# A change to a kernel

A Trainium2 kernel in Tile for eight cores. Each change is traced through the code before it is run; then its result is given, and at the end why.

## The inputs

From the reference program:

~~~python
kernel_name = 'mk_xattn_seq_d2_seqx_r8_ee323d'
~~~

The reference program's inputs, by name, type and shape, before any split over the cores:

~~~text
x: bfloat16 [16, 56, 128]
ctx_768: bfloat16 [16, 1500, 96]
L0_xattn_w_qkv: bfloat16 [128, 384]
L0_xattn_b_qkv: bfloat16 [384]
L0_xattn_w_so: bfloat16 [128, 128]
L0_xattn_b_so: bfloat16 [128]
L0_xattn_w_q: bfloat16 [128, 128]
L0_xattn_b_q: bfloat16 [128]
L0_xattn_w_k: bfloat16 [96, 128]
L0_xattn_b_k: bfloat16 [128]
L0_xattn_w_v: bfloat16 [96, 128]
L0_xattn_b_v: bfloat16 [128]
L0_xattn_w_co: bfloat16 [128, 128]
L0_xattn_b_co: bfloat16 [128]
L0_xattn_w1: bfloat16 [128, 512]
L0_xattn_b1: bfloat16 [512]
L0_xattn_w2: bfloat16 [512, 512]
L0_xattn_b2: bfloat16 [512]
L0_xattn_w3: bfloat16 [512, 128]
L0_xattn_b3: bfloat16 [128]
L0_xattn_ln_g: bfloat16 [128]
L0_xattn_ln_b: bfloat16 [128]
L1_xattn_Wq: bfloat16 [128, 1024]
L1_xattn_Wk: bfloat16 [96, 1024]
L1_xattn_Wv: bfloat16 [96, 1024]
L1_xattn_Wo: bfloat16 [1024, 128]
L1_xattn_bo: bfloat16 [128]
L1_xattn_gamma: bfloat16 [128]
L1_xattn_beta: bfloat16 [128]
~~~

## The kernel

This version passes the check below.

~~~python
import numpy as np
import concourse.bass as bass
import concourse.tile as tile
from concourse import mybir
from concourse.masks import make_identity
BF = mybir.dt.bfloat16
F32 = mybir.dt.float32
ALU = mybir.AluOpType
AX = mybir.AxisListType
ACT = mybir.ActivationFunctionType
ET = mybir.EngineType
NT, TK = 12, 125
NQ = 56
EPS = 1e-5
SUM_MIN, SUM_MAX = 1e-25, 1e34
SHIFT1 = 30.0
ALL = slice(0, 128)
def input_shard_spec():
    return {
        "x": (("core_a", "core_b", "hbm"), None, None),
        "ctx_768": (("core_a", "core_b", "hbm"), None, None),
    }
class K:
    pass
def load_all(tc, ins, pool, k):
    nc = tc.nc
    g = lambda n: ins["L0_xattn_" + n]
    h = lambda n: ins["L1_xattn_" + n]
    def t(name, shape, dt=BF):
        tt = pool.tile(shape, dt, name=name)
        setattr(k, name, tt)
        return tt
    def col(v):
        return v[:].rearrange("(p o) -> p o", o=1)
    def bc(v):
        return v[:].rearrange("(o n) -> o n", o=1).to_broadcast((128, 128))
    sp, ac, gp = nc.sync, nc.scalar, nc.gpsimd
    t("xt", [128, 128])
    nc.vector.memset(k.xt[:], 0.0)
    t("junk", [128, 256])
    nc.vector.memset(k.junk[:], 0.0)
    t("ident", [128, 128])
    make_identity(nc, k.ident[:])
    t("wqkv", [128, 384])
    ac.dma_start(out=k.wqkv[:], in_=g("w_qkv")[:])
    for b in range(2):
        sp.dma_start(out=k.xt[64 * b:64 * b + NQ, :], in_=ins["x"][b])
    m = np.zeros((128, 12), np.float32)
    for p in range(128):
        m[p, (p // 8) % 4] = 1.0 / np.sqrt(8.0)
        m[p, 4 + (p // 8) % 8] = 1.0 / np.sqrt(8.0)
    mtab = nc.inline_tensor(m, name="mask_tab")
    t("masks", [128, 12], F32)
    sp.dma_start(out=k.masks[:], in_=mtab[:])
    t("bqkv", [128, 3])
    sp.dma_start(out=k.bqkv[:], in_=g("b_qkv")[:].rearrange("(c p) -> p c", p=128))
    t("ctx", [TK, 2, NT, 97])
    nc.vector.memset(k.ctx[:, :, :, 96:97], 1.0)
    def ldctx(b, eng):
        eng.dma_start(out=k.ctx[:, b, :, 0:96], in_=ins["ctx_768"][b].rearrange("(p t) c -> p t c", t=NT))
    ldctx(0, sp)
    t("wk", [96, 128])
    sp.dma_start(out=k.wk[:], in_=g("w_k")[:])
    t("cols", [128, 7])
    cs = [g("ln_g"), g("ln_b"), g("b_q"), g("b_k"), g("b_v"), h("gamma"), h("beta")]
    order = [3, 0, 1, 2, 4, 5, 6]
    sp.dma_start(out=k.cols[:, 3:4], in_=col(cs[3]))
    t("wv", [96, 128])
    sp.dma_start(out=k.wv[:], in_=g("w_v")[:])
    t("wso", [128, 128])
    sp.dma_start(out=k.wso[:], in_=g("w_so")[:])
    for i in order[1:4]:
        sp.dma_start(out=k.cols[:, i:i + 1], in_=col(cs[i]))
    t("wq", [128, 128])
    sp.dma_start(out=k.wq[:], in_=g("w_q")[:])
    t("bso_bc", [128, 128])
    gp.dma_start(out=k.bso_bc[:], in_=bc(g("b_so")))
    for n, v in (("lng_bc", g("ln_g")), ("lnb_bc", g("ln_b")), ("bco_bc", g("b_co"))):
        t(n, [128, 128])
        gp.dma_start(out=getattr(k, n)[:], in_=bc(v))
    t("Wq", [128, 1024])
    sp.dma_start(out=k.Wq[:], in_=h("Wq")[:])
    t("Wk", [96, 1024])
    sp.dma_start(out=k.Wk[:], in_=h("Wk")[:])
    ldctx(1, sp)
    t("wco", [128, 128])
    sp.dma_start(out=k.wco[:], in_=g("w_co")[:])
    for i in order[4:]:
        sp.dma_start(out=k.cols[:, i:i + 1], in_=col(cs[i]))
    t("w1", [128, 512])
    sp.dma_start(out=k.w1[:], in_=g("w1")[:])
    t("b12", [128, 2, 4])
    sp.dma_start(out=k.b12[:, 0, :], in_=g("b1")[:].rearrange("(p c) -> p c", c=4))
    sp.dma_start(out=k.b12[:, 1, :], in_=g("b2")[:].rearrange("(p c) -> p c", c=4))
    t("w2", [128, 4, 512])
    sp.dma_start(out=k.w2[:], in_=g("w2")[:].rearrange("(p c) n -> p c n", c=4))
    t("w3", [128, 4, 128])
    sp.dma_start(out=k.w3[:], in_=g("w3")[:].rearrange("(p c) n -> p c n", c=4))
    t("Wv", [96, 1024])
    sp.dma_start(out=k.Wv[:], in_=h("Wv")[:])
    t("Wo", [64, 16, 128])
    sp.dma_start(out=k.Wo[:], in_=h("Wo")[:].rearrange("(h d) n -> d h n", d=64))
    for n, v in (("b3_bc", g("b3")), ("bo_bc", h("bo"))):
        t(n, [128, 128])
        sp.dma_start(out=getattr(k, n)[:], in_=bc(v))
def init(tc, pool, k):
    nc = tc.nc
    gp, dv = nc.gpsimd, nc.vector
    def z(eng, name, shape, dt=BF, val=0.0):
        tt = pool.tile(shape, dt, name=name)
        setattr(k, name, tt)
        eng.memset(tt[:], val)
        return tt
    z(dv, "va", [128, 16, 18])
    for b in range(2):
        dv.memset(k.va[64 * b:64 * b + NQ, :, 9 * b + 8:9 * b + 9], 1.0)
    z(dv, "saT", [128, 2, 64])
    z(dv, "half", [128, 1], F32, -0.5)
    z(dv, "one", [128, 1], F32, 1.0)
    for b in range(2):
        tt = pool.tile([97, 896], BF, name="qp%d" % b)
        setattr(k, "qp%d" % b, tt)
        gp.memset(tt[96:97, :], -SHIFT1)
    k.flag = pool.tile([1, 1], mybir.dt.int32, name="flag")
    z(dv, "recs", [128, 64], F32, 1.0)
    z(dv, "qb0", [128, 16, NQ])
    z(dv, "qb1", [128, 16, NQ])
    k.mine = pool.tile([128, 128], BF, name="mine")
    k.vx = pool.tile([TK, 2, NT, 8, 17], BF, name="vx")
    gp.memset(k.vx[:, 0, :, :, 16:17], 1.0)
    k.P0 = []
    for i in range(4):
        tt = pool.tile([128, 16, 64], BF, name="P0_%d" % i)
        gp.memset(tt[:, :, NQ:64], 1.0)
        k.P0.append(tt)
    k.P1 = [pool.tile([128, 896], BF, name="P1_%d" % i) for i in range(4)]
    gp.memset(k.vx[:, 1, :, :, 16:17], 1.0)
    for b in range(2):
        z(gp, "TT%d" % b, [128, 2, 128])
        z(gp, "n2_%d" % b, [128, 128])
        z(gp, "x2T%d" % b, [128, 128])
        z(gp, "n4_%d" % b, [128, 128])
        z(gp, "h2T%d" % b, [128, 4, 128])
def init_late(tc, pool, k):
    nc = tc.nc
    gp, dv = nc.gpsimd, nc.vector
    k.par = pool.tile([128, 2], F32, name="par")
    mv = k.masks[:, 4:12].rearrange("p (c a) -> p a c", a=2)
    for i in range(2):
        dv.tensor_reduce(out=k.par[:, i:i + 1], in_=mv[:, i:i + 1, :], axis=AX.XY, op=ALU.add)
    dv.tensor_scalar(out=k.par[:], in0=k.par[:], scalar1=float(np.sqrt(8.0)), scalar2=None, op0=ALU.mult)
    k.wcop = pool.tile([128, 2, 128], BF, name="wcop")
    for par in range(2):
        gp.tensor_scalar(out=k.wcop[:, par, :], in0=k.wco[:], scalar1=k.par[:, par:par + 1], scalar2=None,
                         op0=ALU.mult)
    st = pool.tile([128, 6], F32, name="lnb_st")
    dv.bn_stats(out=st[:], in_=k.lnb_bc[:])
    k.lnb_mv = pool.tile([128, 2], F32, name="lnb_mv")
    dv.bn_aggr(out=k.lnb_mv[:], in_=st[:])
    k.lnb_c = pool.tile([128, 128], F32, name="lnb_c")
    gp.tensor_scalar(out=k.lnb_c[:], in0=k.lnb_bc[:], scalar1=k.lnb_mv[:, 0:1], scalar2=2.0 / 128,
                     op0=ALU.subtract, op1=ALU.mult)
    k.lnb_ve = pool.tile([128, 1], F32, name="lnb_ve")
    gp.tensor_scalar(out=k.lnb_ve[:], in0=k.lnb_mv[:, 1:2], scalar1=EPS, scalar2=None, op0=ALU.add)
    k.UT = pool.tile([96, 16, 2, 64], BF, name="UT")
    gp.memset(k.UT[:, :, :, NQ:64], 0.0)
    k.x3b = pool.tile([128, 128], F32, name="x3b")
    gp.memset(k.x3b[:], 0.0)
def moments(tc, P, src, sl, nm):
    nc = tc.nc
    st = P.w.tile([128, 6], F32, name="st" + nm)
    nc.vector.bn_stats(out=st[sl, :], in_=src)
    mv = P.w.tile([128, 2], F32, name="mv" + nm)
    nc.vector.bn_aggr(out=mv[sl, :], in_=st[sl, :])
    return mv
def stats(tc, P, k, src, sl, nm):
    nc = tc.nc
    mv = moments(tc, P, src, sl, nm)
    ve = P.w.tile([128, 1], F32, name="ve" + nm)
    nc.gpsimd.tensor_scalar(out=ve[sl, :], in0=mv[sl, 1:2], scalar1=EPS, scalar2=None, op0=ALU.add)
    rs = P.w.tile([128, 1], F32, name="rs" + nm)
    nc.gpsimd.tensor_tensor(out=rs[sl, :], in0=ve[sl, :], in1=k.half[sl, :], op=ALU.pow)
    return mv, rs
def normed(tc, dst, src, mv, rs, sl):
    tc.nc.vector.tensor_scalar(out=dst[sl, :], in0=src, scalar1=mv[sl, 0:1], scalar2=rs[sl, 0:1],
                               op0=ALU.subtract, op1=ALU.mult)
def evac(nc, act, out, in_):
    if act:
        nc.scalar.copy(out=out, in_=in_)
    else:
        nc.vector.tensor_copy(out=out, in_=in_)
def bank(P, where, dt=F32):
    n = 512 if dt == F32 else 1024
    if where == "s":
        t = P.sc.tile([128, 2, n], dt, name="scps")
        return t[:, 0, :]
    if where == "m":
        return P.m.tile([128, n], dt, name="mps")[:]
    return P.acc.tile([128, n], dt, name="accps" + where)[:]
def prep_ctxT(tc, P, k, b, where, act):
    nc = tc.nc
    for t0 in (0, 6):
        ps = bank(P, where[t0 // 6], BF)
        for i in range(6):
            nc.tensor.transpose(out=ps[0:97, i * 128:i * 128 + TK], in_=k.ctx[:, b, t0 + i, :],
                                identity=k.ident[0:TK, 0:TK])
        evac(nc, act, k.ctxT[:, b, t0:t0 + 6, :],
             ps[0:97, 0:768].rearrange("p (t x) -> p t x", x=128)[:, :, 0:TK])
        yield
def prep_k(tc, P, k, b, where, act):
    nc = tc.nc
    for i in range(3):
        ps = bank(P, where[i])
        nc.tensor.matmul(out=ps[:, 0:500], lhsT=k.wk[:],
                         rhs=k.ctxT[0:96, b, 4 * i:4 * i + 4, :].rearrange("p t n -> p (t n)"), start=True, stop=True)
        dst = k.kcT[:, b, 4 * i:4 * i + 4, :].rearrange("p t n -> p (t n)")
        if act:
            nc.scalar.activation(out=dst, in_=ps[:, 0:500], func=ACT.Identity, bias=k.cols32[:, 0:1])
        else:
            nc.vector.tensor_scalar(out=dst, in0=ps[:, 0:500], scalar1=k.cols[:, 3:4], scalar2=None, op0=ALU.add)
        yield
def prep_v(tc, P, k, b, where, act):
    nc = tc.nc
    for i in range(3):
        ps = bank(P, where[i])
        for j in range(4):
            nc.tensor.matmul(out=ps[0:TK, j * 128:(j + 1) * 128], lhsT=k.ctxT[0:96, b, 4 * i + j, :], rhs=k.wv[:],
                             start=(j == 0), stop=True, skip_group_check=True)
        evac(nc, act[i], k.vx[:, b, 4 * i:4 * i + 4, :, 0:16],
             ps[0:TK, :].rearrange("p (t c e) -> p t c e", t=4, c=8))
        yield
def prep_G1(tc, P, k, pool):
    nc = tc.nc
    WqT = pool.tile([128, 8, 128], BF, name="WqT")
    WkT = pool.tile([128, 8, 96], BF, name="WkT")
    ps = bank(P, "1", BF)
    for j in range(8):
        nc.tensor.transpose(out=ps[:, j * 128:(j + 1) * 128], in_=k.Wq[:, j * 128:(j + 1) * 128], identity=k.ident[:])
    nc.vector.tensor_copy(out=WqT[:].rearrange("p j n -> p (j n)"), in_=ps[:])
    yield
    ps = bank(P, "1", BF)
    for j in range(8):
        nc.tensor.transpose(out=ps[:, j * 128:j * 128 + 96], in_=k.Wk[:, j * 128:(j + 1) * 128],
                            identity=k.ident[0:96, 0:96])
    nc.vector.tensor_copy(out=WkT[:], in_=ps[:].rearrange("p (j n) -> p j n", n=128)[:, :, 0:96])
    yield
    k.G1 = pool.tile([128, 2, 8, 96], BF, name="G1")
    for half in range(2):
        pp = [bank(P, "m") for _ in range(2)]
        for jj in range(4):
            j = half * 4 + jj
            for par in range(2):
                nc.tensor.matmul(out=pp[par][:, jj * 96:(jj + 1) * 96], lhsT=WqT[64 * par:64 * par + 64, j, :],
                                 rhs=WkT[64 * par:64 * par + 64, j, :], start=(jj == 0), stop=True,
                                 skip_group_check=True)
        for par in range(2):
            nc.vector.tensor_copy(out=k.G1[:, par, half * 4:half * 4 + 4, :].rearrange("p j n -> p (j n)"),
                                  in_=pp[par][:, 0:384])
        yield
def warm(tc, P, k, n):
    ps = bank(P, "s")
    for _ in range(n):
        tc.nc.tensor.matmul(out=ps[:, 0:256], lhsT=k.junk[:, 0:128], rhs=k.junk[:], start=True, stop=True)
def prep_M1(tc, P, k, pool):
    nc = tc.nc
    WvT = pool.tile([64, 16, 96], BF, name="WvT")
    for half in range(2):
        ps = P.m.tile([128, 1024], BF, name="mps")
        for hh in range(8):
            h = half * 8 + hh
            nc.tensor.transpose(out=ps[0:64, hh * 128:hh * 128 + 96], in_=k.Wv[:, h * 64:(h + 1) * 64],
                                identity=k.ident[0:96, 0:96])
        nc.scalar.copy(out=WvT[:, half * 8:half * 8 + 8, :],
                       in_=ps[0:64, :].rearrange("p (j n) -> p j n", n=128)[:, :, 0:96])
        yield
    k.M1 = pool.tile([96, 16, 128], BF, name="M1")
    for q in range(4):
        ps = P.m.tile([128, 512], F32, name="mps")
        for hh in range(4):
            h = q * 4 + hh
            nc.tensor.matmul(out=ps[0:96, hh * 128:(hh + 1) * 128], lhsT=WvT[:, h, :], rhs=k.Wo[:, h, :],
                             start=(hh == 0), stop=True, skip_group_check=True)
        nc.scalar.mul(out=k.M1[:, q * 4:q * 4 + 4, :].rearrange("p j n -> p (j n)"), in_=ps[0:96, :], mul=0.125)
        yield
def self_attn(tc, P, k, truemax, bg, first):
    nc = tc.nc
    w, sc, mp = P.w, P.sc, P.m
    def step(site):
        for f in bg.get(site, ()):
            f()
    ps = mp.tile([128, 1024], BF, name="mps")
    nc.tensor.transpose(out=ps[:, 0:128], in_=k.xt[:], identity=k.ident[:])
    step("x")
    xT = w.tile([128, 128], BF, name="xT")
    nc.vector.tensor_copy(out=xT[:], in_=ps[:, 0:128])
    pq = mp.tile([128, 512], F32, name="mps")
    for i in range(2):
        nc.tensor.matmul(out=pq[:, i * 128:(i + 1) * 128], lhsT=k.wqkv[:, i * 128:(i + 1) * 128], rhs=xT[:],
                         start=(i == 0), stop=True, skip_group_check=True)
    pv = mp.tile([128, 512], F32, name="mps")
    nc.tensor.matmul(out=pv[:, 0:128], lhsT=xT[:], rhs=k.wqkv[:, 256:384], start=True, stop=True)
    step("qkv")
    kT = w.tile([128, 128], BF, name="kT")
    nc.vector.tensor_scalar(out=kT[:], in0=pq[:, 128:256], scalar1=k.bqkv[:, 1:2], scalar2=None, op0=ALU.add)
    qbd = w.tile([128, 2, 4, NQ], BF, name="qbd")
    for b in range(2):
        nc.vector.scalar_tensor_tensor(
            out=qbd[:, b], in0=pq[:, 64 * b:64 * b + NQ].unsqueeze(1).to_broadcast((128, 4, NQ)),
            scalar=k.bqkv[:, 0:1], in1=k.masks[:, 0:4].unsqueeze(2).to_broadcast((128, 4, NQ)), op0=ALU.add,
            op1=ALU.mult)
    if first:
        k.first_cols()
    for b in range(2):
        rows = slice(64 * b, 64 * b + NQ)
        nc.vector.tensor_copy(out=k.va[rows, :, 9 * b:9 * b + 8],
                              in_=pv[rows, 0:128].rearrange("p (h d) -> p h d", d=8))
    Pe = w.tile([128, 4, 4, NQ], BF, name="Pe")
    if not truemax:
        for gp in range(2):
            s = sc.tile([128, 2, 512], F32, name="scps")
            for gi in range(2):
                g = gp * 2 + gi
                r = slice(32 * g, 32 * g + 32)
                for b in range(2):
                    nc.tensor.matmul(
                        out=s[64 * b:64 * b + 64, gi, 0:4 * NQ], lhsT=kT[r, 64 * b:64 * b + 64],
                        rhs=qbd[r, b].rearrange("p j q -> p (j q)"), start=True, stop=True)
            nc.scalar.activation(out=Pe[:, 2 * gp:2 * gp + 2, :, :].rearrange("p g j q -> p g (j q)"),
                                 in_=s[:, :, 0:4 * NQ], func=ACT.Exp)
    else:
        nc.vector.memset(Pe[:], 0.0)
        qz = w.tile([128, 2, 4, 64], BF, name="qz")
        nc.vector.memset(qz[:], 0.0)
        nc.vector.tensor_copy(out=qz[:, :, :, 0:NQ], in_=qbd[:])
        for gp in range(2):
            s = sc.tile([128, 2, 512], F32, name="scps")
            for gi in range(2):
                g = gp * 2 + gi
                r = slice(32 * g, 32 * g + 32)
                for b in range(2):
                    for j in range(4):
                        nc.tensor.matmul(out=s[64 * b:64 * b + 64, gi, j * NQ:(j + 1) * NQ],
                                         lhsT=qz[r, b, j, :], rhs=kT[r, 64 * b:64 * b + NQ],
                                         start=(j == 0), stop=True, skip_group_check=True)
            sv = s[:, :, 0:4 * NQ].rearrange("p g (j q) -> p g j q", j=4)
            mx = w.tile([128, 2, 4], F32, name="samx")
            nc.vector.tensor_reduce(out=mx[:], in_=sv, axis=AX.X, op=ALU.max)
            sd = w.tile([128, 2, 4, NQ], F32, name="sasd")
            nc.vector.tensor_tensor(out=sd[:], in0=sv, in1=mx[:].unsqueeze(3).to_broadcast((128, 2, 4, NQ)),
                                    op=ALU.subtract)
            pn = w.tile([128, 2, 4, NQ], BF, name="sapn")
            nc.scalar.activation(out=pn[:], in_=sd[:], func=ACT.Exp)
            pt = mp.tile([128, 1024], BF, name="mps")
            for gi in range(2):
                for j in range(4):
                    for b in range(2):
                        rows = slice(64 * b, 64 * b + NQ)
                        c0 = (gi * 4 + j) * 64
                        nc.tensor.transpose(out=pt[rows, c0:c0 + NQ], in_=pn[rows, gi, j, :],
                                            identity=k.ident[rows, 64 * b:64 * b + NQ])
            for b in range(2):
                rows = slice(64 * b, 64 * b + NQ)
                nc.vector.tensor_copy(out=Pe[rows, 2 * gp:2 * gp + 2, :, :],
                                      in_=pt[rows, 0:512].rearrange("p (g j q) -> p g j q", g=2, j=4)[:, :, :, 0:NQ])
    step("S")
    po = mp.tile([128, 512], F32, name="mps")
    for hh in range(16):
        nc.tensor.matmul(out=po[0:NQ, hh * 18:(hh + 1) * 18], lhsT=Pe[:, hh // 4, hh % 4, :], rhs=k.va[:, hh, :],
                         start=(hh == 0), stop=True, skip_group_check=True)
    pov = po[0:NQ, 0:288].rearrange("p (h b e) -> p h b e", b=2, e=9)
    rec = k.recs[0:NQ, 0:32].rearrange("p (h b) -> p h b", b=2)
    nc.vector.reciprocal(out=rec, in_=pov[:, :, :, 8])
    sa = w.tile([NQ, 2, 16, 8], BF, name="sa")
    nc.vector.tensor_tensor(
        out=sa[:], in0=pov[:, :, :, 0:8].rearrange("p h b d -> p b h d"),
        in1=rec.rearrange("p h b -> p b h").unsqueeze(3).to_broadcast((NQ, 2, 16, 8)), op=ALU.mult)
    step("AV")
    ps = mp.tile([128, 1024], BF, name="mps")
    for b in range(2):
        nc.tensor.transpose(out=ps[:, 64 * b:64 * b + NQ], in_=sa[:, b, :, :].rearrange("p h d -> p (h d)"),
                            identity=k.ident[0:NQ, 0:NQ])
    nc.vector.tensor_scalar(out=k.saT[:, :, 0:NQ], in0=ps[:, 0:128].rearrange("p (b q) -> p b q", b=2)[:, :, 0:NQ],
                            scalar1=k.bqkv[:, 2:3], scalar2=None, op0=ALU.add)
    step("sa")
    po = mp.tile([128, 512], F32, name="mps")
    nc.tensor.matmul(out=po[:, 0:128], lhsT=k.ident[:], rhs=k.xt[:], start=True, stop=False)
    nc.tensor.matmul(out=po[:, 0:128], lhsT=k.ident[:], rhs=k.bso_bc[:], start=False, stop=False)
    nc.tensor.matmul(out=po[:, 0:128], lhsT=k.saT[:].rearrange("p b q -> p (b q)"), rhs=k.wso[:], start=False, stop=True)
    mv, rs = stats(tc, P, k, po[:, 0:128], ALL, "1")
    n1 = w.tile([128, 128], BF, name="n1")
    normed(tc, n1, po[:, 0:128], mv, rs, ALL)
    step("ln")
    ps = mp.tile([128, 1024], BF, name="mps")
    nc.tensor.transpose(out=ps[:, 0:128], in_=n1[:], identity=k.ident[:])
    x1T = w.tile([128, 128], BF, name="x1T")
    nc.vector.tensor_scalar(out=x1T[:], in0=ps[:, 0:128], scalar1=k.cols[:, 0:1], scalar2=k.cols[:, 1:2],
                            op0=ALU.mult, op1=ALU.add)
    step("x1T")
    pq = mp.tile([128, 512], F32, name="mps")
    nc.tensor.matmul(out=pq[:, 0:128], lhsT=k.wq[:], rhs=x1T[:], start=True, stop=True)
    qbs = [k.qb0, k.qb1]
    for b in range(2):
        for hf in range(2):
            r = slice(64 * hf, 64 * hf + 64)
            nc.vector.scalar_tensor_tensor(
                out=qbs[b][r, 8 * hf:8 * hf + 8, :],
                in0=pq[r, 64 * b:64 * b + NQ].unsqueeze(1).to_broadcast((64, 8, NQ)), scalar=k.cols[r, 2:3],
                in1=k.masks[r, 4:12].unsqueeze(2).to_broadcast((64, 8, NQ)), op0=ALU.add, op1=ALU.mult)
    step("pq")
    return x1T, qbs
class Attend0:
    layer = 0
    def __init__(self, tc, P, k, b, qb):
        self.__dict__.update(locals())
    def S(self, t):
        nc, k, b = self.tc.nc, self.k, self.b
        s = self.P.sc.tile([128, 2, 512], F32, name="scps")
        qf = self.qb[:].rearrange("p h q -> p (h q)")
        for hf in range(2):
            nc.tensor.matmul(out=s[0:TK, hf, 0:448], lhsT=k.kcT[:, b, t, :], rhs=qf[:, 448 * hf:448 * hf + 448],
                             start=True, stop=True)
        pt = k.P0[t % 4]
        nc.scalar.activation(out=pt[0:TK, :, 0:NQ].rearrange("p (f h) q -> p f h q", f=2),
                             in_=s[0:TK, :, 0:448].rearrange("p f (h q) -> p f h q", q=NQ), func=ACT.Exp)
    def acc_tiles(self):
        self.acc = [self.P.acc.tile([128, 512], F32, name="accps%d" % i)
                    for i in (range(2) if self.layer else (self.b,))]
    def AV(self, t):
        if t == 0:
            self.acc_tiles()
        for c in range(8):
            self.av(t, c, self.k.P0[t % 4][:, 2 * c:2 * c + 2, :].rearrange("p h q -> p (h q)"))
    def av(self, t, c, lhsT):
        nc, k = self.tc.nc, self.k
        nc.tensor.matmul(out=self.acc[0][:, c * 17:(c + 1) * 17], lhsT=lhsT[0:TK, :], rhs=k.vx[:, self.b, t, c, :],
                         start=(t == 0 and c == 0), stop=(t == NT - 1), skip_group_check=True)
    def slow(self):
        nc, k, w, P, b = self.tc.nc, self.k, self.P.w, self.P, self.b
        qsh = w.tile([128, 16, 64], BF, name="qsh")
        nc.vector.memset(qsh[:], 0.0)
        nc.vector.tensor_copy(out=qsh[:, :, 0:NQ], in_=self.qb[:])
        self.acc_tiles()
        for c in range(8):
            slow_chunk(self, c, lambda c: qsh[:, 2 * c:2 * c + 2, :].rearrange("p h q -> p (h q)"), k.kcT, 128)
    def post(self):
        tc, P, k, b = self.tc, self.P, self.k, self.b
        nc = tc.nc
        w, mp = P.w, P.m
        sl = slice(64 * b, 64 * b + NQ)
        c0 = self.acc[0][:, 0:136].rearrange("p (c e) -> p c e", e=17)
        rec = k.recs[:, 32 + 8 * b:40 + 8 * b]
        nc.vector.reciprocal(out=rec, in_=c0[:, :, 16])
        U = w.tile([128, 8, 16], BF, name="U0")
        nc.vector.tensor_tensor(out=U[:], in0=c0[:, :, 0:16], in1=rec.unsqueeze(2).to_broadcast((128, 8, 16)),
                                op=ALU.mult)
        yield
        yield
        ps = mp.tile([128, 1024], BF, name="mps")
        nc.tensor.transpose(out=ps[:, 0:128], in_=U[:].rearrange("p c e -> p (c e)"), identity=k.ident[:])
        TT = getattr(k, "TT%d" % b)
        nc.vector.tensor_scalar(out=TT[:, :, 64 * b:64 * b + NQ],
                                in0=ps[:, 0:128].rearrange("p (a q) -> p a q", a=2)[:, :, 0:NQ],
                                scalar1=k.cols[:, 4:5], scalar2=None, op0=ALU.add)
        yield
        po = mp.tile([128, 512], F32, name="mps")
        nc.tensor.matmul(out=po[:, 0:128], lhsT=self.x1T[:], rhs=k.ident[:], start=True, stop=False)
        nc.tensor.matmul(out=po[:, 0:128], lhsT=k.ident[:], rhs=k.bco_bc[:], start=False, stop=False)
        for par in range(2):
            nc.tensor.matmul(out=po[:, 0:128], lhsT=TT[:, par, :], rhs=k.wcop[:, par, :], start=False,
                             stop=(par == 1))
        mv, rs = stats(tc, P, k, po[sl, 0:128], sl, "2")
        n2 = getattr(k, "n2_%d" % b)
        normed(tc, n2, po[sl, 0:128], mv, rs, sl)
        for _ in range(5):
            yield
        def tr(n, g, bb, dst):
            ps = mp.tile([128, 1024], BF, name="mps")
            nc.tensor.transpose(out=ps[:, 0:128], in_=n[:], identity=k.ident[:])
            nc.vector.tensor_scalar(out=dst, in0=ps[:, 64 * b:64 * b + NQ], scalar1=k.cols[:, g:g + 1],
                                    scalar2=k.cols[:, bb:bb + 1], op0=ALU.mult, op1=ALU.add)
        x2T = getattr(k, "x2T%d" % b)
        tr(n2, 0, 1, x2T[:, sl])
        yield
        w1v = k.w1[:].rearrange("p (n c) -> p c n", c=4)
        w2v = k.w2[:].rearrange("p a (n c) -> p a c n", c=4)
        def ff(li, mms):
            ph = mp.tile([128, 512], F32, name="mps")
            nc.tensor.matmul(out=ph[:, 0:4 * NQ].rearrange("p (c q) -> p c q", c=4), lhsT=k.ident[:],
                             rhs=k.b12[:, li, :].unsqueeze(2).to_broadcast((128, 4, NQ)), start=True, stop=False,
                             skip_group_check=True)
            for c in range(4):
                mms(ph[:, c * NQ:(c + 1) * NQ], c)
            return ph
        def m1(o, c):
            nc.tensor.matmul(out=o, lhsT=w1v[:, c, :], rhs=x2T[:, sl], start=False, stop=True, skip_group_check=True)
        ph = ff(0, m1)
        h1T = w.tile([128, 4, NQ], BF, name="h1T")
        nc.vector.tensor_scalar(out=h1T[:].rearrange("p c q -> p (c q)"), in0=ph[:, 0:4 * NQ], scalar1=0.0,
                                scalar2=None, op0=ALU.max)
        yield
        def m2(o, c):
            for kc in range(4):
                nc.tensor.matmul(out=o, lhsT=w2v[:, kc, c, :], rhs=h1T[:, kc, :], start=False, stop=(kc == 3),
                                 skip_group_check=True)
        ph = ff(1, m2)
        h2T = getattr(k, "h2T%d" % b)
        nc.vector.tensor_scalar(out=h2T[:, :, 64 * b:64 * b + NQ],
                                in0=ph[:, 0:4 * NQ].rearrange("p (c q) -> p c q", c=4), scalar1=0.0, scalar2=None,
                                op0=ALU.max)
        yield
        po = mp.tile([128, 512], F32, name="mps")
        nc.tensor.matmul(out=po[:, 0:128], lhsT=x2T[:], rhs=k.ident[:], start=True, stop=False)
        nc.tensor.matmul(out=po[:, 0:128], lhsT=k.ident[:], rhs=k.b3_bc[:], start=False, stop=False)
        for kc in range(4):
            nc.tensor.matmul(out=po[:, 0:128], lhsT=h2T[:, kc, :], rhs=k.w3[:, kc, :], start=False, stop=(kc == 3))
        mv, rs = stats(tc, P, k, po[sl, 0:128], sl, "3")
        def f(name, n=1):
            return w.tile([128, n], F32, name=name)
        a, junk, x3 = f("ga", 128), f("gj", 128), f("x3", 128)
        cov, vq, m4, v4, rs4 = f("cov"), f("vq"), f("m4"), f("v4"), f("rs4")
        nc.vector.scalar_tensor_tensor(out=a[sl, :], in0=po[sl, 0:128], scalar=mv[sl, 0:1], in1=k.lng_bc[sl, :],
                                       op0=ALU.subtract, op1=ALU.mult)
        ma = moments(tc, P, a[sl, :], sl, "4")
        nc.vector.scalar_tensor_tensor(out=junk[sl, :], in0=a[sl, :], scalar=1.0, in1=k.lnb_c[sl, :], op0=ALU.mult,
                                       op1=ALU.mult, accum_out=cov[sl, :])
        nc.vector.tensor_scalar(out=vq[sl, :], in0=ma[sl, 1:2], scalar1=rs[sl, :], scalar2=cov[sl, :], op0=ALU.mult,
                                op1=ALU.add)
        nc.vector.tensor_scalar(out=v4[sl, :], in0=vq[sl, :], scalar1=rs[sl, :], scalar2=k.lnb_ve[sl, :],
                                op0=ALU.mult, op1=ALU.add)
        nc.gpsimd.tensor_tensor(out=rs4[sl, :], in0=v4[sl, :], in1=k.half[sl, :], op=ALU.pow)
        nc.vector.scalar_tensor_tensor(out=x3[sl, :], in0=a[sl, :], scalar=rs[sl, 0:1], in1=k.lnb_bc[sl, :],
                                       op0=ALU.mult, op1=ALU.add)
        nc.vector.tensor_scalar(out=m4[sl, :], in0=ma[sl, 0:1], scalar1=rs[sl, :], scalar2=k.lnb_mv[sl, 0:1],
                                op0=ALU.mult, op1=ALU.add)
        n4 = getattr(k, "n4_%d" % b)
        nc.vector.tensor_scalar(out=n4[sl, :], in0=x3[sl, :], scalar1=m4[sl, :], scalar2=rs4[sl, :],
                                op0=ALU.subtract, op1=ALU.mult)
        nc.gpsimd.tensor_tensor(out=k.x3b[sl, :], in0=x3[sl, :], in1=k.bo_bc[sl, :], op=ALU.add)
        for _ in range(8):
            yield
        hT = w.tile([128, NQ], BF, name="hT")
        tr(n4, 5, 6, hT[:])
        yield
        self.qp = getattr(k, "qp%d" % b)
        for hf in range(2):
            ps = mp.tile([128, 512], F32, name="mps")
            for hh in range(8):
                h = hf * 8 + hh
                nc.tensor.matmul(out=ps[0:96, hh * NQ:(hh + 1) * NQ], lhsT=k.G1[:, h % 2, h // 2, :], rhs=hT[:],
                                 start=(hh == 0), stop=True, skip_group_check=True)
            evac(nc, hf, self.qp[0:96, hf * 448:(hf + 1) * 448], ps[0:96, 0:448])
            yield
def slow_chunk(at, c, lhs, kT, kd):
    nc, k, w, P, b = at.tc.nc, at.k, at.P.w, at.P, at.b
    ss = []
    mx = w.tile([128, 3], F32, name="mx")
    for i, nk in enumerate((2, 1)):
        s = P.sc.tile([128, 2, 512], F32, name="scps")
        for u in range(nk):
            t0 = (2 * i + u) * 4
            nc.tensor.matmul(out=s[:, u, 0:500], lhsT=lhs(c), rhs=kT[0:kd, b, t0:t0 + 4, :].rearrange("p t n -> p (t n)"),
                             start=True, stop=True)
        nc.vector.tensor_reduce(out=mx[:, i:i + 1], in_=s[:, 0:nk, 0:500], axis=AX.XY, op=ALU.max)
        ss.append(s)
    nc.vector.tensor_reduce(out=mx[:, 2:3], in_=mx[:, 0:2], axis=AX.X, op=ALU.max, negate=True)
    pn = w.tile([128, 3, 500], BF, name="pn")
    nc.scalar.activation(out=pn[:, 0:2, :], in_=ss[0][:, :, 0:500], func=ACT.Exp, bias=mx[:, 2:3])
    nc.scalar.activation(out=pn[:, 2, :], in_=ss[1][:, 0, 0:500], func=ACT.Exp, bias=mx[:, 2:3])
    pnf = pn[:].rearrange("p a n -> p (a n)")
    for t0 in (0, 6):
        tp = P.m.tile([128, 1024], BF, name="mps")
        for i in range(6):
            t = t0 + i
            nc.tensor.transpose(out=tp[0:TK, i * 128:(i + 1) * 128], in_=pnf[:, t * TK:(t + 1) * TK], identity=k.ident[:])
        pt = w.tile([128, 768], BF, name="pslow")
        nc.vector.tensor_copy(out=pt[0:TK, :], in_=tp[0:TK, 0:768])
        for i in range(6):
            at.av(t0 + i, c, pt[:, i * 128:(i + 1) * 128])
def range_check(tc, P, k):
    nc = tc.nc
    c = P.w.tile([128, 64], F32, name="rc_c")
    bad = P.w.tile([128, 64], F32, name="rc_b")
    cnt = P.w.tile([128, 1], F32, name="rc_n")
    nc.vector.tensor_scalar(out=c[:], in0=k.recs[:], scalar1=1.0 / SUM_MAX, scalar2=1.0 / SUM_MIN, op0=ALU.max,
                            op1=ALU.min)
    nc.vector.scalar_tensor_tensor(out=bad[:], in0=c[:], scalar=1.0, in1=k.recs[:], op0=ALU.mult,
                                   op1=ALU.not_equal, accum_out=cnt[:])
    pf = P.m.tile([128, 512], F32, name="mps")
    nc.tensor.matmul(out=pf[0:1, 0:1], lhsT=cnt[:], rhs=k.one[:], start=True, stop=True)
    nc.scalar.copy(out=k.flag[:], in_=pf[0:1, 0:1])
class Attend1(Attend0):
    layer = 1
    def S(self, t):
        nc, k, b = self.tc.nc, self.k, self.b
        s = self.P.sc.tile([128, 2, 512], F32, name="scps")
        for hf in range(2):
            nc.tensor.matmul(out=s[0:TK, hf, 0:448], lhsT=k.ctxT[:, b, t, :],
                             rhs=self.qp[:, hf * 448:(hf + 1) * 448], start=True, stop=True)
        nc.scalar.activation(out=k.P1[t % 4][0:TK, :].rearrange("p (f n) -> p f n", f=2), in_=s[0:TK, :, 0:448],
                             func=ACT.Exp)
    def AV(self, t):
        if t == 0:
            self.acc_tiles()
        for c in range(7):
            self.av(t, c, self.k.P1[t % 4][:, c * 128:(c + 1) * 128])
    def av(self, t, c, lhsT):
        col = (c % 4) * 97
        self.tc.nc.tensor.matmul(out=self.acc[c // 4][:, col:col + 97], lhsT=lhsT[0:TK, :],
                                 rhs=self.k.ctx[:, self.b, t, :],
                                 start=(t == 0 and c % 4 == 0), stop=(t == NT - 1), skip_group_check=True)
    def slow(self):
        self.acc_tiles()
        for c in range(7):
            slow_chunk(self, c, lambda c: self.qp[0:96, c * 128:(c + 1) * 128], self.k.ctxT, 96)
    def post(self, check=True):
        tc, P, k, b = self.tc, self.P, self.k, self.b
        nc = tc.nc
        w, mp = P.w, P.m
        sl = slice(64 * b, 64 * b + NQ)
        U = w.tile([128, 7, 96], BF, name="U1")
        pts = []
        for bk, n in ((0, 4), (1, 3)):
            a = self.acc[bk][:, 0:97 * n].rearrange("p (c e) -> p c e", e=97)
            c0 = 4 * bk
            rec = k.recs[:, 48 + 7 * b + c0:48 + 7 * b + c0 + n]
            nc.vector.reciprocal(out=rec, in_=a[:, :, 96])
        for bk, n in ((0, 4), (1, 3)):
            a = self.acc[bk][:, 0:97 * n].rearrange("p (c e) -> p c e", e=97)
            c0 = 4 * bk
            rec = k.recs[:, 48 + 7 * b + c0:48 + 7 * b + c0 + n]
            if bk and b:
                for c in range(n):
                    nc.scalar.activation(out=U[:, c0 + c, :], in_=a[:, c, 0:96], func=ACT.Copy, scale=rec[:, c:c + 1])
            else:
                nc.vector.tensor_tensor(out=U[:, c0:c0 + n, :], in0=a[:, :, 0:96],
                                        in1=rec.unsqueeze(2).to_broadcast((128, n, 96)), op=ALU.mult)
        yield
        yield
        UT = k.UT[:, :, b, :]
        ps = mp.tile([128, 1024], BF, name="mps")
        ps2 = mp.tile([128, 1024], BF, name="mps")
        for c in range(7):
            o = ps[0:96, c * 128:(c + 1) * 128] if c < 4 else ps2[0:96, (c - 4) * 128:(c - 3) * 128]
            nc.tensor.transpose(out=o, in_=U[:, c, :], identity=k.ident[:])
        nc.vector.tensor_copy(out=UT[:, 0:9, 0:NQ], in_=ps[0:96, 0:504].rearrange("p (h q) -> p h q", q=NQ))
        nc.vector.tensor_copy(out=UT[:, 9, 0:8], in_=ps[0:96, 504:512])
        evac(nc, b, UT[:, 9, 8:NQ], ps2[0:96, 0:48])
        evac(nc, b, UT[:, 10:16, 0:NQ], ps2[0:96, 48:384].rearrange("p (h q) -> p h q", q=NQ))
        yield
        if not b:
            return
        po = mp.tile([128, 512], F32, name="mps")
        for h in range(16):
            nc.tensor.matmul(out=po[:, 0:128], lhsT=k.UT[:, h].rearrange("p b q -> p (b q)"), rhs=k.M1[:, h, :],
                             start=(h == 0), stop=(h == 15))
        if check:
            range_check(tc, P, k)
        nc.vector.tensor_tensor(out=k.mine[:], in0=po[:, 0:128], in1=k.x3b[:], op=ALU.add)
        yield
def chain(*gens):
    for g in gens:
        for _ in g:
            yield
def drain(g):
    for _ in g:
        pass
def pipeline(tc, P, k, pool, truemax, first=True):
    nc = tc.nc
    if first:
        k.ctxT = pool.tile([97, 2, NT, TK], BF, name="ctxT")
        k.kcT = pool.tile([128, 2, NT, TK], BF, name="kcT")
        k.cols32 = pool.tile([128, 1], F32, name="cols32")
        k.first_cols = lambda: nc.vector.tensor_copy(out=k.cols32[:], in_=k.cols[:, 3:4])
        g1 = prep_G1(tc, P, k, pool)
        ct = prep_ctxT(tc, P, k, 0, "01", True)
        kk = prep_k(tc, P, k, 0, "sss", True)
        v = prep_v(tc, P, k, 0, "0s0", (True, True, False))
        def nx(g, n=1):
            return [lambda: next(g, None)] * n
        def wm(n):
            return [lambda: warm(tc, P, k, n)]
        warm(tc, P, k, 10)
        bg = {"x": wm(2), "qkv": wm(4), "S": nx(ct), "AV": nx(ct), "ln": nx(kk, 3) + nx(g1) + nx(v),
              "x1T": nx(v), "pq": []}
        late = iter(nx(v) + nx(g1, 3))
    else:
        bg = {}
    x1T, qbs = self_attn(tc, P, k, truemax, bg, first)
    a0 = [Attend0(tc, P, k, b, qbs[b]) for b in range(2)]
    a1 = [Attend1(tc, P, k, b, None) for b in range(2)]
    for a in a0:
        a.x1T = x1T
    def link(b):
        a1[b].qp = a0[b].qp
    if truemax:
        for b in range(2):
            a0[b].slow()
            drain(a0[b].post())
            link(b)
            a1[b].slow()
            drain(a1[b].post(False))
        return
    init_late(tc, pool, k)
    prep_b = chain(prep_ctxT(tc, P, k, 1, "mm", False), prep_k(tc, P, k, 1, "mmm", False),
                   prep_v(tc, P, k, 1, "mmm", (False,) * 3))
    bgs = [prep_b]
    posts = []
    def advance(gens):
        while gens:
            try:
                next(gens[0])
                return True
            except StopIteration:
                gens.pop(0)
        return False
    tiles = [(a, t) for a in (a0[0], a0[1], a1[0], a1[1]) for t in range(NT)]
    n = len(tiles)
    for i in range(n + 2):
        if i < n:
            a, t = tiles[i]
            if a.layer == 1 and t == 0:
                while advance(posts):
                    advance(bgs)
                link(a.b)
            if a is a0[1] and t == 0:
                drain(prep_b)
            a.S(t)
            if i in (1, 2, 4, 6):
                next(late)()
            advance(posts)
        if i >= 2:
            a, t = tiles[i - 2]
            a.AV(t)
            if t == NT - 1:
                if a.layer == 1:
                    while advance(bgs):
                        pass
                posts.append(a.post())
                if a is a0[0]:
                    bgs.append(prep_M1(tc, P, k, pool))
            advance(posts)
        if i > 1 and (i < NT or i >= NT + 4):
            advance(bgs)
    while advance(posts):
        pass
def kernel(tc, ins, outs):
    nc = tc.nc
    k, P = K(), K()
    with tc.sbuf_pool(name="const", bufs=1) as cp, tc.sbuf_pool(name="work", bufs=2) as wp, \
            tc.psum_pool(name="sc", bufs=2) as scp, tc.psum_pool(name="acc", bufs=1) as accp, \
            tc.psum_pool(name="mp", bufs=2) as mpp:
        P.w, P.sc, P.acc, P.m = wp, scp, accp, mpp
        every = cp.tile([128, 8, 128], BF, name="every")
        with tc.manual_schedule(engines={ET.PE, ET.Activation, ET.DVE, ET.Pool, ET.SP}):
            load_all(tc, ins, cp, k)
            init(tc, cp, k)
            pipeline(tc, P, k, cp, False)
        bad = nc.values_load(k.flag[0:1, 0:1], min_val=0, max_val=128 * 64)
        with tc.If(bad > 0, preferred_fallthrough_block=False):
            pipeline(tc, P, k, cp, True, first=False)
        with tc.collective(replica_groups=[list(range(8))], shared_outs=[every[:]], sems=1) as cc:
            (recv,) = cc.sems
            cc.remote_dma_broadcast_einops(every[:], k.mine[:], remote_sem=recv, repeat="R p f -> S p R f")
            cc.wait_inc(recv, 16, acquire=[every[:]])
        for b in range(2):
            nc.sync.dma_start(out=outs[0][:].rearrange("(r b) q d -> b q r d", b=2)[b],
                              in_=every[64 * b:64 * b + NQ, :, :])
~~~

## The check

Each version is built for the chip and then run in the instruction-level simulator with its race detector on. The run must end, and the outputs must be finite and agree with the reference within bounds. A version can fail by a data race, a semaphore race, a deadlock, NaN or inf, wrong values, a read of memory that it has not written, or a refusal by the build. The simulator fills memory that was never written with NaN and refuses most reads of bytes that still belong to an earlier tile. Tile gives a tile its slot at its first write; tiles of one tag take their slots in the order in which the code first writes them, while other ready work may be reordered; a deadlock over slots is found when the kernel is built.

## Change 1, to the kernel above

~~~diff
--- before.py
+++ after.py
@@ -141,6 +141,9 @@
         z(gp, "x2T%d" % b, [128, 128])
         z(gp, "n4_%d" % b, [128, 128])
         z(gp, "h2T%d" % b, [128, 4, 128])
+def init_mask(tc, pool, k):
+    k.mask56 = pool.tile([128, 8, NQ], BF, name="mask56")
+    tc.nc.vector.tensor_copy(out=k.mask56[:], in_=k.masks[:, 4:12].unsqueeze(2).to_broadcast((128, 8, NQ)))
 def init_late(tc, pool, k):
     nc = tc.nc
     gp, dv = nc.gpsimd, nc.vector
@@ -236,13 +239,13 @@
     ps = bank(P, "1", BF)
     for j in range(8):
         nc.tensor.transpose(out=ps[:, j * 128:(j + 1) * 128], in_=k.Wq[:, j * 128:(j + 1) * 128], identity=k.ident[:])
-    nc.vector.tensor_copy(out=WqT[:].rearrange("p j n -> p (j n)"), in_=ps[:])
+    nc.scalar.copy(out=WqT[:].rearrange("p j n -> p (j n)"), in_=ps[:])
     yield
     ps = bank(P, "1", BF)
     for j in range(8):
         nc.tensor.transpose(out=ps[:, j * 128:j * 128 + 96], in_=k.Wk[:, j * 128:(j + 1) * 128],
                             identity=k.ident[0:96, 0:96])
-    nc.vector.tensor_copy(out=WkT[:], in_=ps[:].rearrange("p (j n) -> p j n", n=128)[:, :, 0:96])
+    nc.scalar.copy(out=WkT[:], in_=ps[:].rearrange("p (j n) -> p j n", n=128)[:, :, 0:96])
     yield
     k.G1 = pool.tile([128, 2, 8, 96], BF, name="G1")
     for half in range(2):
@@ -257,8 +260,8 @@
             nc.vector.tensor_copy(out=k.G1[:, par, half * 4:half * 4 + 4, :].rearrange("p j n -> p (j n)"),
                                   in_=pp[par][:, 0:384])
         yield
-def warm(tc, P, k, n):
-    ps = bank(P, "s")
+def warm(tc, P, k, n, where="m"):
+    ps = bank(P, where)
     for _ in range(n):
         tc.nc.tensor.matmul(out=ps[:, 0:256], lhsT=k.junk[:, 0:128], rhs=k.junk[:], start=True, stop=True)
 def prep_M1(tc, P, k, pool):
@@ -310,6 +313,7 @@
             op1=ALU.mult)
     if first:
         k.first_cols()
+        init_mask(tc, k.pool, k)
     for b in range(2):
         rows = slice(64 * b, 64 * b + NQ)
         nc.vector.tensor_copy(out=k.va[rows, :, 9 * b:9 * b + 8],
@@ -399,15 +403,17 @@
     pq = mp.tile([128, 512], F32, name="mps")
     nc.tensor.matmul(out=pq[:, 0:128], lhsT=k.wq[:], rhs=x1T[:], start=True, stop=True)
     qbs = [k.qb0, k.qb1]
-    for b in range(2):
+    q0 = w.tile([128, 128], BF, name="q0")
+    nc.vector.tensor_scalar(out=q0[:], in0=pq[:, 0:128], scalar1=k.cols[:, 2:3], scalar2=None, op0=ALU.add)
+    def qblock(b):
         for hf in range(2):
             r = slice(64 * hf, 64 * hf + 64)
-            nc.vector.scalar_tensor_tensor(
-                out=qbs[b][r, 8 * hf:8 * hf + 8, :],
-                in0=pq[r, 64 * b:64 * b + NQ].unsqueeze(1).to_broadcast((64, 8, NQ)), scalar=k.cols[r, 2:3],
-                in1=k.masks[r, 4:12].unsqueeze(2).to_broadcast((64, 8, NQ)), op0=ALU.add, op1=ALU.mult)
+            nc.vector.tensor_tensor(out=qbs[b][r, 8 * hf:8 * hf + 8, :],
+                                    in0=q0[r, 64 * b:64 * b + NQ].unsqueeze(1).to_broadcast((64, 8, NQ)),
+                                    in1=k.mask56[r], op=ALU.mult)
+    qblock(0)
     step("pq")
-    return x1T, qbs
+    return x1T, qbs, qblock
 class Attend0:
     layer = 0
     def __init__(self, tc, P, k, b, qb):
@@ -667,6 +673,7 @@
 def pipeline(tc, P, k, pool, truemax, first=True):
     nc = tc.nc
     if first:
+        k.pool = pool
         k.ctxT = pool.tile([97, 2, NT, TK], BF, name="ctxT")
         k.kcT = pool.tile([128, 2, NT, TK], BF, name="kcT")
         k.cols32 = pool.tile([128, 1], F32, name="cols32")
@@ -674,18 +681,18 @@
         g1 = prep_G1(tc, P, k, pool)
         ct = prep_ctxT(tc, P, k, 0, "01", True)
         kk = prep_k(tc, P, k, 0, "sss", True)
-        v = prep_v(tc, P, k, 0, "0s0", (True, True, False))
+        v = prep_v(tc, P, k, 0, "00m", (True, True, False))
         def nx(g, n=1):
             return [lambda: next(g, None)] * n
-        def wm(n):
-            return [lambda: warm(tc, P, k, n)]
-        warm(tc, P, k, 10)
-        bg = {"x": wm(2), "qkv": wm(4), "S": nx(ct), "AV": nx(ct), "ln": nx(kk, 3) + nx(g1) + nx(v),
-              "x1T": nx(v), "pq": []}
-        late = iter(nx(v) + nx(g1, 3))
+        def wm(n, where="m"):
+            return [lambda: warm(tc, P, k, n, where)]
+        warm(tc, P, k, 10, "s")
+        bg = {"x": wm(2, "s"), "qkv": wm(4, "s"), "S": nx(ct) + wm(3, "1"), "AV": nx(ct) + wm(3),
+              "ln": nx(kk, 2) + nx(v) + nx(g1), "x1T": nx(kk), "pq": nx(g1) + nx(v)}
+        late = {3: nx(v), 1: nx(g1), 2: nx(g1), 11: [lambda: qblock(1)]}
     else:
         bg = {}
-    x1T, qbs = self_attn(tc, P, k, truemax, bg, first)
+    x1T, qbs, qblock = self_attn(tc, P, k, truemax, bg, first)
     a0 = [Attend0(tc, P, k, b, qbs[b]) for b in range(2)]
     a1 = [Attend1(tc, P, k, b, None) for b in range(2)]
     for a in a0:
@@ -693,6 +700,7 @@
     def link(b):
         a1[b].qp = a0[b].qp
     if truemax:
+        qblock(1)
         for b in range(2):
             a0[b].slow()
             drain(a0[b].post())
@@ -725,8 +733,8 @@
             if a is a0[1] and t == 0:
                 drain(prep_b)
             a.S(t)
-            if i in (1, 2, 4, 6):
-                next(late)()
+            for f in late.get(i, ()):
+                f()
             advance(posts)
         if i >= 2:
             a, t = tiles[i - 2]
~~~

### Trace

1. The diff in order.
 - New `init_mask`: const tile `mask56` [128, 8, 56] bf16, copied on DVE from `masks[:, 4:12]`.
 - `prep_G1`: the `WqT` and `WkT` evacuations from tag `accps1` move from DVE to ACT.
 - `warm`: gains `where`, default tag `mps`.
 - `self_attn`: `init_mask` is called after `first_cols`. `q0` [128, 128] bf16 takes `pq` plus the bias, `qblock(b)` builds `qb0`/`qb1`, only `qblock(0)` runs there, and the closure is returned.
 - `pipeline`: sets `k.pool`; `prep_v` banks go from "0s0" to "00m"; `bg` is redistributed; `late` becomes a dict keyed by trip; the truemax path calls `qblock(1)`.

2. Names first. `k.pool = pool` is the first line under `if first:`, ahead of `self_attn`, so `init_mask(tc, k.pool, k)` finds it. On the If path `first=False`: `mask56` is already on `k`, from a bufs=1 pool, and is not reallocated. The lambda `lambda: qblock(1)` names a local of `pipeline` that is bound by `x1T, qbs, qblock = self_attn(...)`. It is called only in the tile loop, after that binding. `late` is not touched on the truemax path, which returns earlier.

3. Does `mask56` have its bytes before its first read? The source `masks` is loaded whole by DMA in `load_all`; the copy covers 128×8×56, every element. `qblock(0)` comes much later in the code, also on DVE, and Tile tracks this read after write. The value 1/sqrt(8) = 0.353553 becomes 0.25×181/128 = 0.353516 in bf16, a relative error near 1e-4. The mask is otherwise 0.

4. Operands of `qblock`. For hf=1, `r` is 64:128; `q0[r, ...]` broadcasts to (64, 8, 56), `k.mask56[r]` is [64, 8, 56] and the output is `qbs[b][64:128, 8:16, :]`. Both SBUF inputs and the output start at partition 64; for hf=0 all start at 0. The Trainium skill's VectorE page warns of two SBUF inputs starting in different quadrants; these do not. The earlier form's masks had the same index pairing: row p selects (p//8)%8 within eight heads, so the block-diagonal content is unchanged.

5. Can `q0` hold bad data? `pq[:, 0:128]` is written whole by one matmul with `start=True`, from a whole `x1T`. Pad columns 56..63 of each half come from zero rows of `xt`, zero pads of `saT` and `bso_bc`, with EPS in the variance, so they are finite; the multiplies do not read them. Rounding q to bf16 before multiplying adds about 2^-9 relative on top of the final rounding into the bf16 `qb`. The scores were already computed from bf16 q, so the error stays of the same order.

6. When is `qb1` needed? Tiles 0..11 belong to `a0[0]`, and 12..23 to `a0[1]`. At i=11 the loop runs `a.S(11)` for b=0, then `late[11]` calls `qblock(1)`. At i=12 `S(0)` of `a0[1]` reads `qb1`. The writer precedes the reader in the code, and Tile orders DVE before PE. Could another tile take the slot of `q0` before i=11? Tag `q0` in `work` has only this one tile in the pass, so the read at i=11 finds the same data. In the truemax path `qblock(1)` runs before `a0[0].slow()`, and so before `a0[1].slow()` reads `qb1`.

7. Counting generator steps.
 - `ct`: one at "S", one at "AV": two of two.
 - `kk`: two at "ln", one at "x1T": three of three, ahead of `S(0)`.
 - `g1`: "ln" (`WqT`), "pq" (`WkT`), i=1 (G1 half 0), i=2 (half 1): four of four.
 - `v`: "ln" (tiles 0..3), "pq" (4..7), i=3 (8..11).
 `AV(t)` runs at i=t+2, so `AV(8)` is at i=10, after the write at i=3; `AV(0)` at i=2 has tiles 0..3. `G1` is first read in `post` of `a0[0]`, queued at i=13. All the reads follow their writers.

8. Slots of the `acc` tags, bufs=1. `accps0`: ct half 0, v 0, v 1, then the accumulator at `AV(0)`, i=2. Each earlier tile's evacuation comes before the next first write in the code. `accps1`: warm at "S", ct half 1, `WqT`, `WkT`, then `a0[1]`'s accumulator at i=14. The warm tile has no reader, so its release hangs only on its matmuls. Third v now goes to `mps`, so it cannot wait for the live accumulator `accps0`; with "0" there at i=3 it would have.

9. Slots of `mps`, bufs=2. Is a warm on "m" called while two are live? At "qkv" both `pq` and `pv` await readers, but that call says "s"; at "x" also "s". At "AV" the warm takes "m": `po` has been read by `rec` and `sa` already, so nothing pending remains. At i=1 and i=2 G1 takes two at once: `pq` was read by `q0` before, and `advance(bgs)` at i=2 comes later, as a finished unit. At i=3 `v` opens one and closes it before `advance(bgs)`. No tile is held across a yield here, so no cycle forms.

10. Slots of `scps`: `kk` at "ln" and "x1T" takes one each, read by ACT at once, with no score tile pending at those sites. The two warms on "s" precede the scores and are never read.

11. ACT copies in `prep_G1`. ACT may read PSUM at any dtype, by the skill's PSUM page; the outputs are SBUF bf16. `ps[:]` [128, 1024] was written by eight 128-column transposes. For `WkT` only 96 of each 128 columns are read, exactly those written on all 128 partitions. The G1 matmuls then wait on ACT instead of DVE. ACT's neighbours in order are the `kk` and `v` evacuations, whose inputs come earlier on PE; `Wq` and `Wk` arrive by DMA from queues that depend on none of this. No loop of waits appears.

12. Warm PSUM accesses: the banks belong to their own tiles, `start=True` each, reading the zeroed `junk`. The next tile's PE writes follow on the same engine, with the slot release tracked. Added SBUF is 896 B plus 2×256 B, small.

13. Weighed: no step left a fault. The riskiest new access is the read of `qb1` at i=12 after the deferred build, closed by `late` trip 11 lying ahead of `S` in trip 12 with `q0` still in its slot. Next is the accumulator of `accps0` at i=2, closed by "00m". The remaining doubt is the extra bf16 rounding of q against the bound. The forecast is that the version passes.

Verdict before the run: it passes the check (chance of passing: 90 in 100).

### Result

The version passed the check.

## Why change 1 passed

A near version deadlocked:

~~~text
concourse.bass_interp.DeadlockException: Deadlock detected!
Tile accps0_483 (needed by I-484, InstMatmult from kernel.py::230) is waiting for a slot of tag 'accps0' (without tag= or offset=, a tile's tag is its name) of pool 'acc' (bufs=1); all of that tag's slots are held by accps0_462.
If the tiles on a line above must be live at the same time, raise bufs= for their tag or give some of them another tag.
Core 0, ins I-485, InstMatmult from kernel.py::230 deadlocked waiting for instruction I-484, InstMatmult from kernel.py::230 to start in instruction I-485
[cut]
~~~

From that version to this one:

~~~diff
--- before.py
+++ after.py
@@ -682,5 +682,5 @@
         ct = prep_ctxT(tc, P, k, 0, "01", True)
         kk = prep_k(tc, P, k, 0, "sss", True)
-        v = prep_v(tc, P, k, 0, "000", (True, True, False))
+        v = prep_v(tc, P, k, 0, "00m", (True, True, False))
         def nx(g, n=1):
             return [lambda: next(g, None)] * n
~~~

The place most likely to break is the last `prep_v` group. The new `late` runs it at i=3. One trip earlier, at i=2, `AV(0)` of `a0[0]` has already opened the accumulator `accps0`, in a pool with `bufs=1`. That accumulator is read only in `post`, created at i=13 after `AV(11)`. `AV(1)` to `AV(11)` therefore stand behind the `prep_v` matmuls in PE's program order under `manual_schedule`, and `AV(8)` to `AV(11)` also read the `vx` columns that this group writes.

With "000" the third `bank(P, where[i])` would ask for `accps0` at that moment. The near run's message says this: `accps0_483` waits for a slot held by `accps0_462`, and I-485 waits for I-484. Line 230 is the matmul of `prep_v`: the diff's hunk header puts the first `ps = bank(P, "1", BF)` of `prep_G1` at line 239, nine lines below it. The holder `accps0_462` is the accumulator, because the tiles of `ct` and of the first two `prep_v` groups are evacuated before `AV(0)` opens it, and no other tile takes that tag before i=3. Only this string differs between the two versions. With `bufs=1` a tag has one slot, and the message shows the later tile waiting while the earlier one holds it.

"00m" sends the third group to tag `mps`, which has two slots and whose earlier tiles are already read or, like the warm tile, have no reader. The first two groups, at "ln" and "pq", take `accps0` before `AV(0)` opens it. In the kernel before the change the third group also used `accps0`, but ran at i=1, ahead of `AV(0)`.

On a chip. No chip run of this version is shown, and a pass in the simulator leaves that open.

The trace in hindsight. The forecast was right, and step 8 decided it: it set the accumulator at i=2 against the third group at i=3 and said that with "0" there it would have waited, which the near run confirms. Step 10 has one false number: "The two warms on "s" precede the scores"; three calls use "s", namely `warm(tc, P, k, 10, "s")`, `wm(2, "s")` and `wm(4, "s")`. All three still precede the scores, so the conclusion stands. The same step's "takes one each" holds for each call of `kk` but not for each site: at "ln" `nx(kk, 2)` takes two `scps` tiles, one after the other, each read by ACT, which does no harm. The result settles step 13's doubt about the extra bf16 rounding of q, for this check's inputs.

To carry over. To keep from a deadlock when background work is moved to later trips of a pipelined loop, list for each bank tag which tile is live at the new trip; under `manual_schedule` with PE listed, a group that takes a one-slot tag while a long-lived accumulator holds it, ahead of that accumulator's remaining matmuls in PE's program order, blocks the very matmuls that would free it.
